# A change to a kernel

A Trainium2 kernel in raw Bass. Each change is traced through the code before it is run; then its result is given, and at the end why.

## The inputs

From the reference program:

~~~python
kernel_name = 'mk_gnn_preln_d2_gnn_r8_460af6'
~~~

The reference program's inputs, by name, type and shape:

~~~text
x: float32 [1250, 512]
src: int32 [21250]
dst: int32 [21250]
node_vec1: float32 [1250, 1]
L0_gnn_f_w1: float32 [64, 16]
L0_gnn_f_b1: float32 [16]
L0_gnn_f_w2: float32 [16, 16]
L0_gnn_f_b2: float32 [16]
L0_gnn_s1_w: float32 [4, 16, 512]
L0_gnn_s1_b: float32 [4, 512]
L0_gnn_b1_w: float32 [4, 16, 512]
L0_gnn_b1_b: float32 [4, 512]
L0_gnn_wq: float32 [4, 512, 512]
L0_gnn_bq: float32 [4, 512]
L0_gnn_wk: float32 [4, 512, 512]
L0_gnn_bk: float32 [4, 512]
L0_gnn_wv: float32 [4, 512, 512]
L0_gnn_bv: float32 [4, 512]
L0_gnn_wo: float32 [4, 512, 512]
L0_gnn_bo: float32 [4, 512]
L0_gnn_s2_w: float32 [4, 16, 512]
L0_gnn_s2_b: float32 [4, 512]
L0_gnn_b2_w: float32 [4, 16, 512]
L0_gnn_b2_b: float32 [4, 512]
L0_gnn_m_w1: float32 [4, 512, 512]
L0_gnn_m_b1: float32 [4, 512]
L0_gnn_m_w2: float32 [4, 512, 512]
L0_gnn_m_b2: float32 [4, 512]
L1_gnn_W1: float32 [512, 512]
L1_gnn_b1: float32 [512]
L1_gnn_W2: float32 [512, 512]
L1_gnn_b2: float32 [512]
~~~

## The kernel

This version passes the check below. Parts that the changes do not touch are left out, as marked.

~~~python
from contextlib import ExitStack
import concourse.bass as bass
from concourse import mybir
ALU = mybir.AluOpType
ACT = mybir.ActivationFunctionType
F32 = mybir.dt.float32
F32R = mybir.dt.float32r
F16 = mybir.dt.float16
BF16 = mybir.dt.bfloat16
I32 = mybir.dt.int32
AX_X = mybir.AxisListType.X
N = 1250
D = 512
E = 21250
L = 4
H = 4
DH = D // H
C = 16
NFREQ = 32
T = 125
NT = N // T
W = 2 * T
NC = NT // 2
KD = D // 128
EC = E // T
QUAD = 4
ECP = EC + QUAD
KC = 96
UNITS = 2 * H
EPS = 1e-5
SCALE = DH ** -0.5
BIG = 1e38
FLOOR = 1e30
MAGIC = 1.5 * 2.0 ** 23
COLS = [(0, 512), (512, 1024), (1024, N)]
PIECES = [(0, 4), (4, 8), (8, NT)]
AHEAD = 2
AHEAD_OF = "sb y yT yTp zC v_e ct ct_t ct_e bst_out bmask bdone ttr Te zt zB zct k_e Tp cnt_out q_st qg wa vt".split()
LOW_ROWS = 112
def build(nc, x, src, dst, node_vec1, f_w1, f_b1, f_w2, f_b2, s1_w, s1_b, b1_w, b1_b, wq, bq, wk, bk, wv, bv,
          wo, bo, s2_w, s2_b, b2_w, b2_b, m_w1, m_b1, m_w2, m_b2, g_W1, g_b1, g_W2, g_b2, out):
    counts_dram = nc.dram_tensor("counts_scratch", [N, N], F32, kind="Internal").ap()
    q_dram = nc.dram_tensor("q_scratch", [NC, 128, KD * W], F32, kind="Internal").ap()
    bias_dram = nc.dram_tensor("edge_bias_scratch", [N, N], F32, kind="Internal").ap()
    with ExitStack() as ctx:
        at = [(nc.sbuf_base + 31) // 32 * 32]
        def place(name, shape, dt, where):
            return nc.alloc_sbuf_tensor_at(name, shape, dt, offset=where)
        def region(nbytes):
            start = at[0]
            at[0] += (nbytes + 31) // 32 * 32
            assert at[0] <= nc.sbuf_usable_end, at[0]
            return start
        def sb(name, shape, dt=F32):
            n = 1
            for k in shape[1:]:
                n *= k
            return place(name, shape, dt, region(n * (2 if dt in (F16, BF16) else 4)))
        def sem(name):
            return ctx.enter_context(nc.semaphore(name))
# ... lines 61 to 63 left out
        V = place("V", [T, 2, NT, D], F32R, r_kv + 2 * 4 * KD * N)
        pbuf = sb("pbuf", [T, 2 * N])
        P = pbuf[:, :].rearrange("p (b n) -> p b n", b=2)
# ... lines 67 to 69 left out
        PT = place("PT", [T, 2, 2, NT, W], F32R, r_pt)
        wa = place("wa", [128, 3, 2, KD, D], F32R, r_pt)
        WV, WK, WQ = (wa[:, i] for i in range(3))
# ... lines 73 to 76 left out
        WO = wm[:, 0]
# ... lines 78 to 108 left out
        deg = sb("deg", [T, NT])
        dis = sb("dis", [T, NT])
        dis0 = sb("dis0", [T, NT])
        dis_a = sb("dis_a", [T, NT])
        dis_b = sb("dis_b", [T, NT])
        def packer(start, end):
            cur = [start]
            def pack(name, shape, dt=F32):
                here = cur[0]
                n = 1
                for k in shape[1:]:
                    n *= k
                cur[0] += (n * (2 if dt in (F16, BF16) else 4) + 31) // 32 * 32
                assert cur[0] <= end + 31, (name, cur[0] - start)
                return place(name, shape, dt, here)
            return pack
        kv_end = r_kv + 2 * 4 * (KD * N + NT * D)
        late = packer(r_kv, kv_end)
        counts = late("counts", [T, NT, N])
# ... lines 128 to 177 left out
        ps = ctx.enter_context(nc.psum_tensor("ps", [128, 8, 512], F32))
# ... lines 179 to 195 left out
        def rows(ap2):
            return ((0, LOW_ROWS), (LOW_ROWS, T))
        def settled(eng):
            eng.sem_inc(s["settled"], 1)
        @block.sync
        def _(sp):
# ... lines 202 to 215 left out
            def load_w(slot, w, name):
                sp.dma_start(slot, w.rearrange("(k p) n -> p k n", p=128)).then_inc(s[name], 16)
            def lay(w, l):
                return w[bass.ds(l, 1)].rearrange("a k n -> (a k) n") if not isinstance(l, int) else w[l]
            def row(b, l):
                return b[bass.ds(l, 1), :] if not isinstance(l, int) else b[l:l + 1, :]
            def load_attn(l, to):
                load_w(to[:, 0], lay(wv, l), "ldA")
                load_w(to[:, 1], lay(wk, l), "ldA")
                load_w(to[:, 2], lay(wq, l), "ldA")
                sp.dma_start(bvb[:, :], row(bv, l).to_broadcast([T, D])).then_inc(s["ldA"], 16)
            def load_ln(l, sw, sbias, bw, bbias):
                for q in (0, 32, 64):
                    sp.dma_start(lnw[q:q + C, 0, :], lay(sw, l)).then_inc(s["ldLN"], 16)
                    sp.dma_start(lnw[q + C:q + C + 1, 0, :], row(sbias, l)).then_inc(s["ldLN"], 16)
                    sp.dma_start(lnw[q:q + C, 1, :], lay(bw, l)).then_inc(s["ldLN"], 16)
                    sp.dma_start(lnw[q + C:q + C + 1, 1, :], row(bbias, l)).then_inc(s["ldLN"], 16)
            def load_o(l):
                load_w(WO, lay(wo, l), "ldO")
                sp.dma_start(bob[:, :], row(bo, l).to_broadcast([T, D])).then_inc(s["ldO"], 16)
            def load_m(l):
                load_w(wm[:, 1], lay(m_w1, l), "ldM")
                load_w(wm[:, 2], lay(m_w2, l), "ldM")
                sp.dma_start(b2b[:, :], row(m_b2, l).to_broadcast([T, D])).then_inc(s["ldM"], 16)
            def load_bias(g, u):
                for a, b in ((0, LOW_ROWS), (LOW_ROWS, T)):
                    start = g * W + u * T + a
                    view = bias_dram[bass.ds(start, b - a), :] if not isinstance(g, int) else bias_dram[start:start + b - a, :]
                    sp.dma_start(bt[a:b, u, :], view).then_inc(s[f"st{u}"], 16)
            def q_view(c):
                return q_dram[c] if isinstance(c, int) else q_dram[bass.ds(c, 1)].rearrange("a p n -> (a p) n")
# ... lines 247 to 249 left out
            load_ln(0, s1_w, s1_b, b1_w, b1_b)
            by_tile = [d.rearrange("(a p) m -> p a m", p=T) for d in (counts_dram, bias_dram)]
            with sp.Fori(0, NT) as t:
                sp.wait_ge(s["ct_e"], AHEAD + 3 * (t + 1))
                sp.dma_start(by_tile[0][:, :, bass.ds(t * T, T)], cblk[:, :, :]).then_inc(s["cnt_out"], 16)
                sp.wait_ge(s["bdone"], AHEAD + t + 1)
                sp.dma_start(by_tile[1][:, :, bass.ds(t * T, T)], blk_bias[:, :, :]).then_inc(s["bst_out"], 16)
# ... lines 257 to 259 left out
            def load_x(c):
                for u in range(2):
                    sp.dma_start(xs[:, u, :], x[(2 * c + u) * T:(2 * c + u + 1) * T, :]).then_inc(s["g_x"], 16)
            def layer(l, last):
                with sp.Fori(0, NC) as c:
                    sp.wait_ge(s["q_e"], KD * (l * NC + c + 1))
                    sp.dma_start(q_view(c), qc_flat).then_inc(s["q_st"], 16)
                sp.wait_ge(s["q_mm"], KD * NC * (l + 1))
                settled(sp)
                for u in range(2):
                    load_bias(0, u)
                sp.wait_ge(s["q_st"], AHEAD + 16 * NC * (l + 1))
                settled(sp)
                sp.dma_start(qc_flat, q_view(0)).then_inc(s["q_ld"], 16)
                sp.wait_ge(s["lnS"], 2 * l + 1)
                settled(sp)
                load_ln(l, s2_w, s2_b, b2_w, b2_b)
                with sp.Fori(0, NC - 1) as g:
                    G = l * NC + g
                    sp.wait_ge(s["qg"], AHEAD + H * (G + 1))
                    sp.dma_start(qc_flat, q_view(g + 1)).then_inc(s["q_ld"], 16)
                    for u in range(2):
                        sp.wait_ge(s["ttr"], AHEAD + (UNITS * G + UNITS - 1 + u))
                        load_bias(g + 1, u)
                sp.wait_ge(s["lnS"], 2 * l + 2)
                settled(sp)
                if not last:
                    load_ln(l + 1, s1_w, s1_b, b1_w, b1_b)
                sp.wait_ge(s["PV"], H * NC * (l + 1))
                settled(sp)
                if not last:
                    load_attn(l + 1, wa_raw)
                else:
                    load_w(wa_raw[:, 0], g_W1, "ldA")
                    sp.dma_start(bvb[:, :], g_b2.rearrange("(a n) -> a n", a=1).to_broadcast([T, D])).then_inc(s["ldA"], 16)
                    load_x(0)
                sp.wait_ge(s["zB"], AHEAD + (2 * NC * (l + 1)))
                settled(sp)
                if not last:
                    load_o(l + 1)
                sp.wait_ge(s["zC"], AHEAD + (2 * NC * (l + 1)))
                if not last:
                    load_m(l + 1)
                else:
                    sp.wait_ge(s["wa"], AHEAD + 3 * L + 1)
                    load_w(W2[:, :, :], g_W2, "ldG")
            with sp.Fori(0, L - 1) as l:
                layer(l, False)
            layer(L - 1, True)
            for c in range(1, NC):
                sp.wait_ge(s["g_xz"], c)
                load_x(c)
            sp.wait_ge(s["cnt_out"], AHEAD + 16 * NT)
            for t in range(NT):
                sp.dma_start(counts[:, t, :], counts_dram[t * T:(t + 1) * T, :]).then_inc(s["g_cnt"], 16)
            for t in range(NT):
                sp.wait_ge(s["g_fz"], t + 1)
                sp.dma_start(out[t * T:(t + 1) * T, :], z[:, t, :]).then_inc(s["g_out"], 16)
            sp.wait_ge(s["g_out"], 16 * NT)
        @block.gpsimd
        def _(pool):
            g = nc.gpsimd
            for name in AHEAD_OF:
                pool.sem_inc(s[name], AHEAD)
            g.memset(ident[:, :], 0.0).then_inc(s["ident"], 1)
            pool.wait_ge(s["ident"], 1)
            g.affine_select(out=ident[:, :], in_=ident[:, :], compare_op=ALU.not_equal, fill=1.0, base=0,
                            pattern=[[-1, 128]], channel_multiplier=1).then_inc(s["ident"], 1)
            g.iota(iota_i[:, :], pattern=[[1, N]], base=0, channel_multiplier=0).then_inc(s["consts"], 1)
            pool.wait_ge(s["consts"], 1)
            g.iota(low_i[:, 0:NT], pattern=[[T, NT]], base=0, channel_multiplier=0).then_inc(s["consts"], 1)
            pool.wait_ge(s["consts"], 2)
            g.iota(low_i[:, NT:NT + 1], pattern=[[0, 1]], base=0, channel_multiplier=1).then_inc(s["consts"], 1)
            pool.wait_ge(s["consts"], 3)
            g.iota(freq_i[0:NFREQ, :], pattern=[[0, 1]], base=1, channel_multiplier=1).then_inc(s["consts"], 1)
            pool.wait_ge(s["consts"], 4)
            g.iota(freq_i[NFREQ:2 * NFREQ, :], pattern=[[0, 1]], base=1, channel_multiplier=1).then_inc(s["consts"], 1)
            pool.wait_ge(s["consts"], 5)
            g.memset(offs[0:NFREQ, :], 0.0).then_inc(s["consts"], 1)
# ... lines 339 to 355 left out
            def split_wa(raw, l, i, loads=64):
                n = 3 * l + i
                pool.wait_ge(s["ldA"], 64 * l + loads)
                settled(pool)
                g.tensor_copy(wa[:, i, 0], raw[:, i]).then_inc(s["wa_hi"], 1)
                pool.wait_ge(s["wa_hi"], n + 1)
                settled(pool)
                g.tensor_tensor(wa[:, i, 1], raw[:, i], wa[:, i, 0].bitcast(F32), ALU.subtract).then_inc(s["wa"], 1)
# ... lines 364 to 367 left out
            def split_ln(i):
                pool.wait_ge(s["ldLN"], 192 * (i + 1))
                pool.wait_ge(s["sb"], AHEAD + NC * i)
                settled(pool)
                g.tensor_copy(lnS[:, :, :], lnw[:, :, :]).then_inc(s["lnhi"], 1)
                pool.wait_ge(s["lnhi"], i + 1)
                settled(pool)
                q = slice(32, 32 + C + 1)
                g.tensor_tensor(lnS[q, :, :], lnw[q, :, :], lnS[q, :, :].bitcast(F32), ALU.subtract).then_inc(s["lnS"], 1)
                pool.wait_ge(s["lnS"], i + 1)
                settled(pool)
            def cond_chunk(f, c):
                pool.wait_ge(s["sb"], AHEAD + f)
                settled(pool)
                g.tensor_copy(condc[:, :], condS[:, bass.ds(c * W, W)].bitcast(F32)).then_inc(s["condc"], 1)
# ... lines 383 to 385 left out
            with pool.Fori(0, NT) as t:
# ... lines 387 to 395 left out
                settled(pool)
                g.tensor_tensor(blk_bias[:, :, :], blk_mask[:, :, :], blk_ln[:, :, :], ALU.add).then_inc(s["bdone"], 1)
            def q_head(G, h):
                pool.wait_ge(s["q_ld"], 16 * (G + 1))
                settled(pool)
                g.tensor_copy(qg[:, 0, h, :], qc[:, h, :]).then_inc(s["qgh"], 1)
                pool.wait_ge(s["qgh"], H * G + h + 1)
                settled(pool)
                g.tensor_tensor(qg[:, 1, h, :], qc[:, h, :], qg[:, 0, h, :].bitcast(F32), ALU.subtract).then_inc(s["qg"], 1)
            def v_split(l, c):
                for u in range(2):
                    i = 2 * (l * NC + c) + u
                    pool.wait_ge(s["vt"], AHEAD + i + 1)
                    settled(pool)
                    vh = V[:, 0, bass.ds(2 * c + u, 1), :].rearrange("p a d -> p (a d)")
                    vl = V[:, 1, bass.ds(2 * c + u, 1), :].rearrange("p a d -> p (a d)")
                    g.tensor_copy(vh, ztmp[:, u, :]).then_inc(s["vhi"], 1)
                    pool.wait_ge(s["vhi"], i + 1)
                    g.tensor_tensor(vl, ztmp[:, u, :], vh.bitcast(F32), ALU.subtract).then_inc(s["v_e"], 1)
            def layer(l, last):
                with pool.Fori(0, NC - 1) as c:
                    cond_chunk(2 * NC * l + c + 1, c + 1)
                    v_split(l, c)
                pool.wait_ge(s["v_mm"], NC * (l + 1))
                settled(pool)
                q_head(l * NC, 0)
                v_split(l, NC - 1)
                for h in range(1, H):
                    q_head(l * NC, h)
                with pool.Fori(0, NC - 1) as g_:
                    G = l * NC + g_
                    for h in range(H):
                        pool.wait_ge(s["S"], UNITS * G + 2 * h + 2)
                        q_head(G + 1, h)
                split_ln(2 * l + 1)
                for c in range(NC):
                    cond_chunk(2 * NC * l + NC + c, c)
                    if c >= 2 and not (last and c > 2):
                        split_wa(wa_raw, l + 1, c - 2, 32 if last else 64)
                if not last:
                    split_ln(2 * l + 2)
                    cond_chunk(2 * NC * (l + 1), 0)
            pool.wait_ge(s["cnt_out"], AHEAD + 16 * NT)
            with pool.Fori(0, L - 1) as l:
                layer(l, False)
# ... lines 441 to 444 left out
        def _(act):
            sc = nc.scalar
            act.wait_ge(s["consts"], 14)
            act.wait_ge(s["emb_f"], 1)
            sc.activation(embT[:, :], phr[:, :], ACT.Sin, scale=6.2831850).then_inc(s["emb"], 1)
            act.wait_ge(s["emb_h"], 3)
            act.wait_ge(s["small_ld"], 16 * 5)
            sc.activation(h1T[:, :], psf[0:C, 0:N], ACT.Silu, bias=fb[:, 0:1]).then_inc(s["h1"], 1)
            sc.preload_act_table_set("natural_log_exp_and_others")
            for i, (a, b) in enumerate(COLS):
                act.wait_ge(s["cond_mm"], 3)
                sc.activation(condT[0:C, a:b], psf[0:C, 2048 + a:2048 + b], ACT.Identity, bias=fb[:, 1:2]).then_inc(s["condT"], 1)
            act.wait_ge(s["i_st"], 2)
            sc.activation(dis_a[:, :], mv_all[:, :, 1], ACT.Ln, bias=eps[:, :]).then_inc(s["i_st"], 1)
            act.wait_ge(s["i_st"], 3)
            sc.activation(dis0[:, :], dis_a[:, :], ACT.Exp, scale=-0.5).then_inc(s["i_st"], 1)
            act.wait_ge(s["i_st"], 9)
            for t in range(NT):
                sc.activation(z[:, t, :], z[:, t, :], ACT.Relu, bias=dis_b[:, t:t + 1], scale=dis[:, t:t + 1]).then_inc(s["z0"], 1)
            with act.Fori(0, NT) as t:
                act.wait_ge(s["ct_mm"], t + 1)
                act.wait_ge(s["ct_t"], AHEAD + 3 * t)
                sc.activation(ct, ps_S, ACT.Copy, accum_out=deg[:, bass.ds(t, 1)]).then_inc(s["ct"], 1)
                act.wait_ge(s["cnt_out"], AHEAD + 16 * t)
                act.wait_ge(s["bmask"], AHEAD + t)
                for p, (a, b) in enumerate(PIECES):
# ... lines 471 to 473 left out
                act.wait_ge(s["bmax"], t + 1)
                sc.activation(blk_ln[:, :, :], blk_max[:, :, :], ACT.Ln).then_inc(s["bln"], 1)
            def rsqrt0(f):
                act.wait_ge(s["stats"], f + 1)
                sc.activation(lnv[:, :], mv[:, :, 1], ACT.Ln, bias=eps[:, :]).then_inc(s["lnv"], 1)
                act.wait_ge(s["lnv"], f + 1)
                sc.activation(r0[:, :], lnv[:, :], ACT.Exp, scale=-0.5).then_inc(s["r0"], 1)
            def yT_out(f):
                for a in range(2):
                    act.wait_ge(s["yTp"], AHEAD + 2 * f + a + 1)
                    sc.activation(yT[:, 0, 2 * a:2 * a + 2].rearrange("p k n -> p (k n)"), ps_yT[:, a, 0:2 * W],
                                  ACT.Copy).then_inc(s["yThi"], 1)
            def q_out(l, c):
                act.wait_ge(s["q_st"], AHEAD + 16 * (l * NC + c))
                act.wait_ge(s["qg"], AHEAD + H * NC * l)
                for j in range(KD):
                    act.wait_ge(s["q_mm"], KD * (l * NC + c) + (j | 1) + 1)
                    sc.activation(qc[:, j, :], ps_q[:, j // 2, (j % 2) * W:(j % 2 + 1) * W], ACT.Identity,
                                  bias=cols[:, bass.ds(l * KD + j, 1)], scale=SCALE).then_inc(s["q_e"], 1)
            def k_out(l, c):
                for j in range(KD):
                    act.wait_ge(s["k_mm"], KD * (l * NC + c) + (j | 1) + 1)
                    sc.activation(kT[:, 0, j, bass.ds(c * W, W)], ps_yT[:, j // 2, (j % 2) * W:(j % 2 + 1) * W], ACT.Identity,
                                  bias=cols[:, bass.ds(l * KD + (L * KD + j), 1)]).then_inc(s["khi"], 1)
            def h_out(l, c):
                for j in range(KD):
                    act.wait_ge(s["h_mm"], KD * (l * NC + c) + (j | 1) + 1)
                    for o, name in ((hT[:, 0, j, :], "hhi"), (qc[:, j, :], "hraw")):
                        sc.activation(o, ps_q[:, j // 2, (j % 2) * W:(j % 2 + 1) * W], ACT.Relu,
                                      bias=cols[:, bass.ds(2 * L * KD + l * KD + j, 1)]).then_inc(s[name], 1)
            def split_m(l):
                act.wait_ge(s["ldM"], 48 * (l + 1))
                act.wait_ge(s["PV"], H * NC * (l + 1))
                for i in range(2):
                    sc.activation(wmS[:, i, 0], wm[:, 1 + i], ACT.Copy).then_inc(s["wm_hi"], 1)
            def exp_unit(U, u):
                act.wait_ge(s["ttr"], AHEAD + U + 1)
                if u is not None:
                    sc.activation(P[:, u, :], P[:, u, :], ACT.Exp, bias=nmx[:, u:u + 1], scale=-1.0,
                                  accum_out=den[:, u:u + 1]).then_inc(s["exp"], 1)
            def turn_out(U, h, u):
                for i, (a, b) in enumerate(PIECES):
                    act.wait_ge(s["Tp"], AHEAD + 3 * U + i + 1)
                    sc.activation(PT[:, h % 2, 0, a:b, u * T:(u + 1) * T],
                                  ps_T[0:T, i, 0:(b - a) * T].rearrange("p (t n) -> p t n", n=T), ACT.Copy).then_inc(s["Thi"], 1)
            def attn_out(G, h):
                act.wait_ge(s["PV"], H * G + h + 1)
                sc.activation(outTg[:, h, :], ps_q[:, h % 2, 0:W], ACT.Copy).then_inc(s["oT"], 1)
            def unit(G, k, last):
                turn_out(UNITS * G + k, k // 2, k % 2)
                if k + 2 < UNITS or not last:
                    exp_unit(UNITS * G + k + 2, k % 2)
            def attn_first(G, before):
                unit(G, 0, False)
                if before:
                    attn_out(G - 1, H - 1)
                unit(G, 1, False)
            def attn_rest(G, last, norm=None):
                for k in range(2, UNITS):
                    unit(G, k, last)
                    if last and k == UNITS - 1:
                        rsqrt0(norm)
                    if k % 2:
                        attn_out(G, k // 2 - 1)
            def layer(l):
                f = 2 * NC * l
                with act.Fori(0, NC - 1) as c:
                    yT_out(f + c)
                    rsqrt0(f + c + 1)
                    q_out(l, c)
                    k_out(l, c)
                yT_out(f + NC - 1)
                q_out(l, NC - 1)
                k_out(l, NC - 1)
                exp_unit(UNITS * NC * l, 0)
                exp_unit(UNITS * NC * l + 1, 1)
                attn_first(l * NC, False)
                with act.Fori(0, NC - 1) as g_:
                    attn_rest(l * NC + g_, False)
                    attn_first(l * NC + g_ + 1, True)
                f2 = 2 * NC * l + NC
                attn_rest(l * NC + NC - 1, True, f2)
                attn_out(l * NC + NC - 1, H - 1)
                split_m(l)
                with act.Fori(0, NC) as c:
                    yT_out(f2 + c)
                    rsqrt0(f2 + c + 1)
                    h_out(l, c)
            rsqrt0(0)
            with act.Fori(0, L) as l:
                layer(l)
            fg = 2 * NC * L
            yT_out(fg)
            act.wait_ge(s["g_dg"], 1)
            sc.activation(dis_a[:, :], dis_b[:, :], ACT.Ln).then_inc(s["g_dg"], 1)
            act.wait_ge(s["g_dg"], 2)
            sc.activation(dis0[:, :], dis_a[:, :], ACT.Exp, scale=-0.5).then_inc(s["g_dg"], 1)
            for c in range(1, NC):
                rsqrt0(fg + c)
                yT_out(fg + c)
            for j in range(KD):
                act.wait_ge(s["g_agd"], j + 1)
                sc.activation(aggT[:, j, :], aggT[:, j, :], ACT.Relu,
                              bias=cols[:, 3 * L * KD + j:3 * L * KD + j + 1]).then_inc(s["g_agT"], 1)
        @block.vector
        def _(dve):
            v = nc.vector
            dve.wait_ge(s["edge_ld"], 16 * 4)
            for i, r in ((0, 128), (1, EC - 128), (2, 128), (3, EC - 128)):
                e = v.tensor_copy(edge_f[0:r, i, :], edge_i[0:r, i, :])
            e.then_inc(s["edge_f"], 1)
            dve.wait_ge(s["consts"], 14)
            v.tensor_copy(low[:, :], low_i[:, :]).then_inc(s["prefix"], 1)
            v.tensor_copy(iota16[:, :], iota_i[:, :])
            v.tensor_scalar(freq[:, :], freq_i[:, :], 1.0 / 16, None, ALU.mult).then_inc(s["prefix"], 1)
            dve.wait_ge(s["prefix"], 2)
            dve.wait_ge(s["small_ld"], 16 * 5)
            v.tensor_scalar(ph[:, :], nb[:, :], freq[:, 0:1], offs[:, 0:1], ALU.mult, ALU.add).then_inc(s["emb_u"], 1)
            dve.wait_ge(s["emb_u"], 1)
            v.tensor_scalar(phr[:, :], ph[:, :], MAGIC, -MAGIC, ALU.add, ALU.add).then_inc(s["emb_r"], 1)
            dve.wait_ge(s["emb_r"], 1)
            v.tensor_tensor(phr[:, :], ph[:, :], phr[:, :], ALU.subtract).then_inc(s["emb_f"], 1)
            dve.wait_ge(s["edge_f"], 1)
            for hf, r in ((0, 128), (1, EC - 128)):
                v.tensor_reduce(mm_[0:r, hf, 0:1], edge_f[0:r, 2 + hf, :], AX_X, ALU.max)
                v.tensor_reduce(mm_[0:r, hf, 1:2], edge_f[0:r, 2 + hf, :], AX_X, ALU.min)
                v.tensor_scalar(mm_[0:r, hf, 4:5], low[0:r, NT:NT + 1], -1.0, float(ECP - 128 * hf), ALU.mult, ALU.add)
                e = v.tensor_scalar(mm_[0:r, hf, 5:6], low[0:r, NT:NT + 1], float(1 + 128 * hf), None, ALU.add)
            e.then_inc(s["rm"], 1)
            dve.wait_ge(s["rm"], 1)
            for hf, r in ((0, 128), (1, EC - 128)):
                v.tensor_scalar(mm_[0:r, hf, 2:3], mm_[0:r, hf, 1:2], float(-T), None, ALU.add)
                e = v.tensor_scalar(rel[0:r, hf, NT:2 * NT], low[0:r, 0:NT], mm_[0:r, hf, 0:1], None, ALU.is_le)
            e.then_inc(s["rel"], 1)
# ... lines 608 to 626 left out
            def tab_step(ins):
                n_tab[0] += 1
                ins.then_inc(s["tab"], 1)
                dve.wait_ge(s["tab"], n_tab[0])
            R = [rtab[:, i * NT:(i + 1) * NT] for i in range(6)]
            tab_step(v.tensor_copy(rtab[:, 0:2 * NT], ps[0:1, 5, 256:256 + 2 * NT]))
            tab_step(v.tensor_tensor(R[3], R[0], R[1], ALU.add))
            tab_step(v.tensor_scalar(R[4], R[3], float(-ECP), 1.0, ALU.add, ALU.max))
            tab_step(v.tensor_scalar(R[2], R[0], -1.0, float(ECP), ALU.mult, ALU.add))
# ... lines 636 to 661 left out
            dve.wait_ge(s["i_st"], 5)
            v.tensor_tensor(dis_b[:, :], dis_a[:, :], dis0[:, :], ALU.mult).then_inc(s["i_st"], 1)
            dve.wait_ge(s["i_st"], 6)
            v.tensor_scalar(dis_a[:, :], dis_b[:, :], -0.5, 1.5, ALU.mult, ALU.add).then_inc(s["i_st"], 1)
            dve.wait_ge(s["i_st"], 7)
            v.tensor_tensor(dis[:, :], dis_a[:, :], dis0[:, :], ALU.mult).then_inc(s["i_st"], 1)
            dve.wait_ge(s["i_st"], 8)
            v.scalar_tensor_tensor(out=dis_b[:, :], in0=mv_all[:, :, 0], scalar=-1.0, in1=dis[:, :], op0=ALU.mult,
# ... lines 670 to 683 left out
            def front_stats(f, c):
                for u in range(2):
                    e = v.bn_stats(stats[:, u, :], tile_of(c, u))
                e.then_inc(s["bn"], 1)
                dve.wait_ge(s["bn"], f + 1)
                settled(dve)
                for u in range(2):
                    e = v.bn_aggr(mv[:, u, :], stats[:, u, :])
                e.then_inc(s["stats"], 1)
            def tile_of(c, u):
                i = 2 * c + u
                return z[:, i, :] if isinstance(i, int) else z[:, bass.ds(i, 1), :].rearrange("p a d -> p (a d)")
            def front_norm(f, c):
# ... lines 697 to 702 left out
                dve.wait_ge(s["nw"], 4 * f + 2)
                v.tensor_scalar(nt_c[:, :], nt_b[:, :], -0.5, 1.5, ALU.mult, ALU.add).then_inc(s["nw"], 1)
                dve.wait_ge(s["nw"], 4 * f + 3)
                v.tensor_tensor(rstd[:, :], nt_c[:, :], r0[:, :], ALU.mult).then_inc(s["nw"], 1)
# ... lines 707 to 710 left out
            def front_mod(f):
                dve.wait_ge(s["sb"], AHEAD + f + 1)
                dve.wait_ge(s["xn"], f + 1)
                dve.wait_ge(s["yTp"], AHEAD + 2 * f)
                for u in range(2):
                    e = v.scalar_tensor_tensor(out=y[:, u, :], in0=ps_sb[:, u, 0, :], scalar=1.0, in1=xn[:, u, :],
                                               op0=ALU.add, op1=ALU.mult)
                e.then_inc(s["ysc"], 1)
                dve.wait_ge(s["ysc"], f + 1)
                for u in range(2):
                    e = v.tensor_tensor(y[:, u, :], y[:, u, :], ps_sb[:, u, 1, :], ALU.add)
                e.then_inc(s["y"], 1)
            def yT_low(f):
                for a in range(2):
                    dve.wait_ge(s["yThi"], 2 * f + a + 1)
                    v.tensor_tensor(yT[:, 1, 2 * a:2 * a + 2].rearrange("p k n -> p (k n)"), ps_yT[:, a, 0:2 * W],
                                    yT[:, 0, 2 * a:2 * a + 2].bitcast(F32).rearrange("p k n -> p (k n)"),
                                    ALU.subtract).then_inc(s["yT"], 1)
            def h_low(l, c):
                for j in range(KD):
                    dve.wait_ge(s["hraw"], KD * (l * NC + c) + j + 1)
                    v.tensor_tensor(hT[:, 1, j, :], qc[:, j, :], hT[:, 0, j, :].bitcast(F32), ALU.subtract).then_inc(s["h_e"], 1)
            def split_m(l, i):
                dve.wait_ge(s["wm_hi"], 2 * l + i + 1)
                v.tensor_tensor(wmS[:, i, 1], wm[:, 1 + i], wmS[:, i, 0].bitcast(F32), ALU.subtract).then_inc(s["wmS"], 1)
            def k_out(l, c):
                for j in range(KD):
                    dve.wait_ge(s["khi"], KD * (l * NC + c) + (j | 1) + 1)
                    v.scalar_tensor_tensor(out=kT[:, 1, j, bass.ds(c * W, W)], in0=ps_yT[:, j // 2, (j % 2) * W:(j % 2 + 1) * W],
                                           scalar=cols[:, bass.ds(l * KD + (L * KD + j), 1)],
                                           in1=kT[:, 0, j, bass.ds(c * W, W)].bitcast(F32), op0=ALU.add,
                                           op1=ALU.subtract).then_inc(s["k_e"], 1)
            def v_out(l, c):
                dve.wait_ge(s["ldA"], 64 * (l + 1))
                dve.wait_ge(s["v_mm"], l * NC + c + 1)
                dve.wait_ge(s["v_e"], AHEAD + 2 * (l * NC + c))
                for u in range(2):
                    v.tensor_tensor(ztmp[:, u, :], ps_q[0:T, u, :], bvb[:, :], ALU.add).then_inc(s["vt"], 1)
            def score_max(G, U, u, first):
                dve.wait_ge(s["S"], U + 1)
                dve.wait_ge(s[f"st{u}"], 32 * (G + 1))
                if not first:
                    dve.wait_ge(s["Tp"], AHEAD + (3 * (U - 1)))
                settled(dve)
                v.tensor_tensor_reduce(out=P[:, u, :], in0=ps_S, in1=bt[:, u, :], scale=-1.0, scalar=FLOOR,
                                       op0=ALU.add, op1=ALU.min, accum_out=nmx[:, u:u + 1]).then_inc(s["ttr"], 1)
            def normalise(U, u):
                dve.wait_ge(s["exp"], U + 1)
                v.tensor_scalar(dmx[:, u:u + 1], den[:, u:u + 1], 1e-30, None, ALU.max).then_inc(s["dmx"], 1)
                dve.wait_ge(s["dmx"], U + 1)
                v.reciprocal(rden[:, u:u + 1], dmx[:, u:u + 1]).then_inc(s["rden"], 1)
                dve.wait_ge(s["rden"], U + 1)
                v.tensor_scalar(P[:, u, :], P[:, u, :], rden[:, u:u + 1], None, ALU.mult).then_inc(s["P"], 1)
            def turn_low(U, h, u):
                for i, (a, b) in enumerate(PIECES):
                    dve.wait_ge(s["Thi"], 3 * U + i + 1)
                    o = PT[:, h % 2, :, a:b, u * T:(u + 1) * T]
                    v.tensor_tensor(o[:, 1], ps_T[0:T, i, 0:(b - a) * T].rearrange("p (t n) -> p t n", n=T),
                                    o[:, 0].bitcast(F32), ALU.subtract).then_inc(s["Te"], 1)
            def attn_add(l, g_):
                dve.wait_ge(s["ldO"], 32 * (l + 1))
                G = l * NC + g_
                for u in range(2):
                    dve.wait_ge(s["wo_mm"], 2 * G + u + 1)
                    v.tensor_tensor(ztmp[:, u, :], ps_q[0:T, u, :], bob[:, :], ALU.add).then_inc(s["zt"], 1)
                for u in range(2):
                    dve.wait_ge(s["zt"], AHEAD + 2 * G + u + 1)
                    v.tensor_tensor(tile_of(g_, u), tile_of(g_, u), ztmp[:, u, :], ALU.add).then_inc(s["zB"], 1)
            def mlp_add(l, c):
                dve.wait_ge(s["ldM"], 48 * (l + 1))
                a = l * NC + c
                for u in range(2):
                    dve.wait_ge(s["o_mm"], 2 * a + u + 1)
                    v.tensor_tensor(ztmp[:, u, :], ps_q[0:T, u, :], b2b[:, :], ALU.add).then_inc(s["zct"], 1)
                    if u == 0:
                        yT_low(2 * NC * l + NC + c + 1)
                for u in range(2):
                    dve.wait_ge(s["zct"], AHEAD + 2 * a + u + 1)
                    v.tensor_tensor(tile_of(c, u), tile_of(c, u), ztmp[:, u, :], ALU.add).then_inc(s["zC"], 1)
            def unit(G, k, last):
                n = k + 2
                if n < UNITS or not last:
                    score_max(G + n // UNITS, UNITS * G + n, n % 2, False)
                turn_low(UNITS * G + k, k // 2, k % 2)
                if n < UNITS or not last:
                    normalise(UNITS * G + n, n % 2)
            def attn_first(l, g_, before):
                for k in range(2):
                    unit(l * NC + g_, k, False)
                if before:
                    attn_add(l, g_ - 1)
            def attn_rest(l, g_, last):
                for k in range(2, UNITS):
                    unit(l * NC + g_, k, last)
            def front_relu(c):
                f = 2 * NC * L + c
                dve.wait_ge(s["g_x"], 32 * (c + 1))
                v.tensor_tensor(z[:, 2 * c:2 * c + 2, :], z[:, 2 * c:2 * c + 2, :], xs[:, :, :], ALU.add).then_inc(s["g_xz"], 1)
                dve.wait_ge(s["g_xz"], c + 1)
                front_stats(f, c)
                front_norm(f, c)
                dve.wait_ge(s["xn"], f + 1)
                dve.wait_ge(s["yTp"], AHEAD + 2 * f)
                v.tensor_scalar(y, xn, 0.0, None, ALU.max).then_inc(s["y"], 1)
            def layer(l, last):
                f = 2 * NC * l
                dve.wait_ge(s["zC"], AHEAD + f)
                settled(dve)
                with dve.Fori(0, NC - 1) as c:
                    front_stats(f + c + 1, c + 1)
                    front_norm(f + c + 1, c + 1)
                    k_out(l, c)
                    front_mod(f + c + 1)
                    v_out(l, c)
                    yT_low(f + c + 1)
                k_out(l, NC - 1)
                v_out(l, NC - 1)
                for u in range(2):
                    score_max(l * NC, UNITS * NC * l + u, u, True)
                for u in range(2):
                    normalise(UNITS * NC * l + u, u)
                attn_first(l, 0, False)
                with dve.Fori(0, NC - 1) as g_:
                    attn_rest(l, g_, False)
                    attn_first(l, g_ + 1, True)
                attn_rest(l, NC - 1, True)
                f2 = 2 * NC * l + NC
                dve.wait_ge(s["zB"], AHEAD + f + 2 * (NC - 1))
                dve.wait_ge(s["Tp"], AHEAD + 3 * UNITS * NC * (l + 1))
                front_stats(f2, 0)
                front_norm(f2, 0)
                front_mod(f2)
                split_m(l, 0)
                attn_add(l, NC - 1)
                yT_low(f2)
                split_m(l, 1)
                dve.wait_ge(s["zB"], AHEAD + f + 2 * NC)
                settled(dve)
                with dve.Fori(0, NC - 1) as c:
                    front_stats(f2 + c + 1, c + 1)
                    front_norm(f2 + c + 1, c + 1)
                    h_low(l, c)
                    front_mod(f2 + c + 1)
                    mlp_add(l, c)
                dve.wait_ge(s["zC"], AHEAD + f + 2 * (NC - 1))
                if last:
                    front_relu(0)
                    h_low(l, NC - 1)
                else:
                    front_stats(f2 + NC, 0)
                    front_norm(f2 + NC, 0)
                    h_low(l, NC - 1)
                    front_mod(f2 + NC)
                mlp_add(l, NC - 1)
            dve.wait_ge(s["z0"], NT)
            dve.wait_ge(s["ct_t"], AHEAD + 3 * NT)
            front_stats(0, 0)
            front_norm(0, 0)
            front_mod(0)
            yT_low(0)
            with dve.Fori(0, L - 1) as l:
                layer(l, False)
            layer(L - 1, True)
            v.tensor_scalar(dis_b[:, :], deg[:, :], 1.0, None, ALU.add).then_inc(s["g_dg"], 1)
            dve.wait_ge(s["g_dg"], 3)
            v.tensor_tensor(dis_a[:, :], dis_b[:, :], dis0[:, :], ALU.mult).then_inc(s["g_dg"], 1)
            dve.wait_ge(s["g_dg"], 4)
            v.tensor_tensor(dis_a[:, :], dis_a[:, :], dis0[:, :], ALU.mult).then_inc(s["g_dg"], 1)
            dve.wait_ge(s["g_dg"], 5)
            v.tensor_scalar(dis_b[:, :], dis_a[:, :], -0.5, 1.5, ALU.mult, ALU.add).then_inc(s["g_dg"], 1)
            dve.wait_ge(s["g_dg"], 6)
            v.tensor_tensor(dis[:, :], dis_b[:, :], dis0[:, :], ALU.mult).then_inc(s["g_dg"], 1)
            dve.wait_ge(s["g_dg"], 7)
            fg = 2 * NC * L
            dve.wait_ge(s["zC"], AHEAD + fg)
            for c in range(NC):
                if c + 1 < NC:
                    front_relu(c + 1)
                for u in range(2):
                    dve.wait_ge(s["g_hs_mm"], 2 * c + u + 1)
                    v.tensor_scalar(hs[:, 2 * c + u, :], ps_q[0:T, u, :], dis[:, 2 * c + u:2 * c + u + 1], None,
                                    ALU.mult).then_inc(s["g_hs"], 1)
                if c + 1 < NC:
                    yT_low(fg + c + 1)
            dve.wait_ge(s["wa"], AHEAD + 3 * L + 1)
            for t in range(NT):
                e = v.tensor_scalar(diags[:, t * T:(t + 1) * T], ident[0:T, 0:T], dis[:, t:t + 1], None, ALU.mult)
            e.then_inc(s["g_diag"], 1)
            dve.wait_ge(s["g_cnt"], 16 * NT)
            for t in range(NT):
                e = v.tensor_tensor(counts[:, t, t * T:(t + 1) * T], counts[:, t, t * T:(t + 1) * T], ident[0:T, 0:T], ALU.add)
            e.then_inc(s["g_A"], 1)
            dve.wait_ge(s["g_bc"], 1)
            v.tensor_copy(disb[:, :], psf[:, 0:N]).then_inc(s["g_disb"], 1)
            dve.wait_ge(s["g_disb"], 1)
            for j in range(KD):
                dve.wait_ge(s["g_ag"], j + 1)
                o = 1536 * (j % 2)
                v.tensor_tensor(aggT[:, j, :], psf[:, o:o + N], disb[:, :], ALU.mult).then_inc(s["g_agd"], 1)
            for t in range(NT):
                dve.wait_ge(s["g_hs_mm"], NT + t + 1)
                v.tensor_scalar(hs[:, t, :], ps_q[0:T, t % 2, :], dis[:, t:t + 1], None, ALU.mult).then_inc(s["g_hs"], 1)
            for t in range(NT):
                dve.wait_ge(s["g_ft"], t + 1)
                v.scalar_tensor_tensor(out=ztmp[:, t % 2, :], in0=ps[0:T, t % 2, :], scalar=dis[:, t:t + 1], in1=bvb[:, :],
                                       op0=ALU.mult, op1=ALU.add).then_inc(s["g_fin"], 1)
                dve.wait_ge(s["g_fin"], t + 1)
                v.tensor_tensor(z[:, t, :], z[:, t, :], ztmp[:, t % 2, :], ALU.add).then_inc(s["g_fz"], 1)
        @block.tensor
        def _(pe):
# ... lines 921 to 939 left out
            for a, b in COLS:
                mm(psf[0:C, a:b], fw1[:, :], embT[:, a:b], start=True, stop=True).then_inc(s["emb_h"], 1)
            pe.wait_ge(s["h1"], 1)
            pe.wait_ge(s["cols"], 1)
            pe.wait_ge(s["tabi"], 1)
            pe.wait_ge(s["edgeT"], 1)
            for a, b in COLS:
                mm(psf[0:C, 2048 + a:2048 + b], fw2[:, :], h1T[:, a:b], start=True, stop=True).then_inc(s["cond_mm"], 1)
            pe.wait_ge(s["consts"], 14)
            pe.wait_ge(s["condT"], 3)
            mm(ps[0:T, 7, :], zeros16[:, 0:T], zeros16[:, :], start=True, stop=True).then_inc(s["oh_used"], QUAD)
            with pe.Fori(0, NT) as t:
                quads = pe.value_load(tab[0:1, bass.ds(t + NT, 1)], min_val=1, max_val=EC // QUAD + 1)
# ... lines 953 to 973 left out
            def product(out_, lhs, rhs, start, stop):
                for i, (a, b) in enumerate(((0, 0), (0, 1), (1, 0))):
                    e = mm(out_, lhs(a), rhs(b), start=start and i == 0, stop=stop and i == 2)
                return e
            def scale_bias(f, i):
                pe.wait_ge(s["condc"], f + 1)
                pe.wait_ge(s["lnS"], i + 1)
                pe.wait_ge(s["y"], AHEAD + f)
                for u in range(2):
                    for a in range(2):
                        e = mm(ps_sb[:, u, a, :], condc[:, u * T:(u + 1) * T], lnS[:, a, :], start=True, stop=True)
                e.then_inc(s["sb"], 1)
            def turn_y(f, k_e=None):
                pe.wait_ge(s["y"], AHEAD + f + 1)
                pe.wait_ge(s["yT"], AHEAD + 2 * f)
                if k_e is not None:
                    pe.wait_ge(s["k_e"], AHEAD + k_e)
                for k in range(KD):
                    for u in range(2):
                        o = (k % 2) * W + u * T
                        e = turn(ps_yT[:, k // 2, o:o + T], y[:, u, k * 128:(k + 1) * 128], ident[0:T, 0:T])
                    if k % 2:
                        e.then_inc(s["yTp"], 1)
            def features(out_banks, w, rhs, name, f=None, free=None):
                for j in range(KD):
                    if free is not None and j % 2 == 0:
                        pe.wait_ge(s[free[0]], AHEAD + free[1] - 1 + j // 2)
                    for k in range(KD):
                        if f is not None and j == 0 and k % 2 == 0:
                            pe.wait_ge(s["yT"], AHEAD + 2 * f + k // 2 + 1)
                        e = product(out_banks[:, j // 2, (j % 2) * W:(j % 2 + 1) * W], lambda i: w[:, i, k, j * 128:(j + 1) * 128],
                                    lambda i: rhs[:, i, k, :], k == 0, k == KD - 1)
                    e.then_inc(s[name], 1)
            def nodes(u, lhs, w, blocks=None):
                for k in range(KD):
                    if blocks is not None:
                        pe.wait_ge(s["h_e"], blocks + k + 1)
                    e = product(ps_q[0:T, u, :], lambda i: lhs[:, i, k, u * T:(u + 1) * T], lambda i: w[:, i, k, :],
                                k == 0, k == KD - 1)
                return e
# ... lines 1014 to 1026 left out
            def mlp(l, c, next_norm):
                a, f = l * NC + c, 2 * NC * l + NC + c
                pe.wait_ge(s["wmS"], 2 * l + 1)
                features(ps_q, wmS[:, 0], yT, "h_mm", f, ("zct", 2 * a))
                if next_norm is not None:
                    scale_bias(f + 1, next_norm)
                pe.wait_ge(s["hraw"], KD * a + 2)
                pe.wait_ge(s["wmS"], 2 * l + 2)
                nodes(0, hT, wmS[:, 1], KD * a).then_inc(s["o_mm"], 1)
                turn_y(f + 1)
                pe.wait_ge(s["hraw"], KD * (a + 1))
                nodes(1, hT, wmS[:, 1]).then_inc(s["o_mm"], 1)
            def scores(G, U, h, u):
                pe.wait_ge(s["qg"], AHEAD + (H * G + h + 1))
                pe.wait_ge(s["ttr"], AHEAD + U)
                for a, b in COLS:
                    e = product(psf[0:T, a:b], lambda i: qg[:, i, h, u * T:(u + 1) * T], lambda i: kT[:, i, h, a:b], True, True)
                e.then_inc(s["S"], 1)
            def turn_probs(U, u):
                pe.wait_ge(s["P"], U + 1)
                pe.wait_ge(s["Te"], AHEAD + 3 * U)
                for p, (a, b) in enumerate(PIECES):
                    for m in range(a, b):
                        e = turn(ps_T[0:T, p, (m - a) * T:(m - a + 1) * T], P[:, u, m * T:(m + 1) * T], ident[0:T, 0:T])
                    e.then_inc(s["Tp"], 1)
            def attend(G, h, part):
# ... lines 1053 to 1062 left out
                if part != 0:
                    e.then_inc(s["PV"], 1)
            def unit(G, k, last):
                n = k + 2
                if n < UNITS or not last:
                    scores(G + n // UNITS, UNITS * G + n, n % UNITS // 2, n % 2)
                turn_probs(UNITS * G + k, k % 2)
            def attn_first(G, before):
                for k in range(2):
                    unit(G, k, False)
                    if before and k == 0:
                        attend(G - 1, H - 1, 2)
                    elif before:
                        attn_project(G - 1)
            def attn_rest(G, last):
                for k in range(2, UNITS):
                    unit(G, k, last)
                    attend(G, k // 2 - 1, k % 2)
            def attn_project(G):
                pe.wait_ge(s["oT"], H * (G + 1))
                for u in range(2):
                    for k in range(KD):
                        e = mm(ps_q[0:T, u, :], outTg[:, k, u * T:(u + 1) * T], WO[:, k, :], start=(k == 0), stop=(k == KD - 1))
                    e.then_inc(s["wo_mm"], 1)
            def layer(l, last):
                pe.wait_ge(s["zct"], AHEAD + 2 * NC * l)
                settled(pe)
                with pe.Fori(0, NC - 1) as c:
                    project(l, c, True)
                project(l, NC - 1, False)
                pe.wait_ge(s["k_e"], AHEAD + KD * NC * (l + 1))
                for u in range(2):
                    scores(l * NC, UNITS * NC * l + u, 0, u)
                pe.wait_ge(s["v_e"], AHEAD + 2 * NC * (l + 1))
                settled(pe)
                attn_first(l * NC, False)
                pe.wait_ge(s["ldO"], 32 * (l + 1))
                settled(pe)
                with pe.Fori(0, NC - 1) as g_:
                    attn_rest(l * NC + g_, False)
                    attn_first(l * NC + g_ + 1, True)
                attn_rest(l * NC + NC - 1, True)
                pe.wait_ge(s["ttr"], AHEAD + UNITS * NC * (l + 1))
                pe.wait_ge(s["Te"], AHEAD + 3 * UNITS * NC * (l + 1))
                scale_bias(2 * NC * l + NC, 2 * l + 1)
                attend(l * NC + NC - 1, H - 1, 2)
                attn_project(l * NC + NC - 1)
                turn_y(2 * NC * l + NC)
                pe.wait_ge(s["zt"], AHEAD + 2 * NC * (l + 1))
                settled(pe)
                with pe.Fori(0, NC - 1) as c:
                    mlp(l, c, 2 * l + 1)
                mlp(l, NC - 1, None if last else 2 * l + 2)
# ... lines 1116 to 1124 left out
            for c in range(NC):
                pe.wait_ge(s["yT"], AHEAD + 2 * (fg + c + 1))
                pe.wait_ge(s["g_hs"], 2 * c)
                for u in range(2):
# ... lines 1129 to 1163 left out
_P = "L0_gnn_"
_INS = ["x", "src", "dst", "node_vec1"] + [_P + n for n in (
    "f_w1 f_b1 f_w2 f_b2 s1_w s1_b b1_w b1_b wq bq wk bk wv bv wo bo s2_w s2_b b2_w b2_b m_w1 m_b1 m_w2 m_b2").split()] + [
    "L1_gnn_W1", "L1_gnn_b1", "L1_gnn_W2", "L1_gnn_b2"]
def kernel(**inputs):
# ... lines 1169 to 1174 left out
    for name in _INS:
        a = _np.ascontiguousarray(inputs[name])
        arrays[f"in_{name}_dram"] = a
        args.append(nc.dram_tensor(f"in_{name}_dram", a.shape, _mybir.dt.from_np(a.dtype), kind="ExternalInput").ap())
    args.append(nc.dram_tensor("out_0_dram", (N, D), F32, kind="ExternalOutput").ap())
# ... lines 1180 to 1183 left out
~~~

## The check

Each version is built for the chip and then run in the instruction-level simulator with its race detector on. The run must end, and the outputs must be finite and agree with the reference within bounds. A version can fail by a data race, a semaphore race, a deadlock, NaN or inf, wrong values, a read of memory that it has not written, or a refusal by the build. The simulator fills memory that was never written with NaN and refuses most reads of bytes that still belong to an earlier tile.

## Change 1, to the kernel above

~~~diff
--- before.py
+++ after.py
@@ -306,12 +306,16 @@
             with sp.Fori(0, L - 1) as l:
                 layer(l, False)
             layer(L - 1, True)
+            sp.wait_ge(s["cnt_out"], AHEAD + 16 * NT)
+            loaded = 0
             for c in range(1, NC):
                 sp.wait_ge(s["g_xz"], c)
                 load_x(c)
-            sp.wait_ge(s["cnt_out"], AHEAD + 16 * NT)
-            for t in range(NT):
-                sp.dma_start(counts[:, t, :], counts_dram[t * T:(t + 1) * T, :]).then_inc(s["g_cnt"], 16)
+                if c == 1:
+                    sp.wait_ge(s["o_mm"], 2 * NC * L)
+                while loaded < min(NT, 3 * c):
+                    sp.dma_start(counts[:, loaded, :], counts_dram[loaded * T:(loaded + 1) * T, :]).then_inc(s["g_cnt"], 16)
+                    loaded += 1
             for t in range(NT):
                 sp.wait_ge(s["g_fz"], t + 1)
                 sp.dma_start(out[t * T:(t + 1) * T, :], z[:, t, :]).then_inc(s["g_out"], 16)
@@ -535,7 +539,12 @@
                         rsqrt0(norm)
                     if k % 2:
                         attn_out(G, k // 2 - 1)
-            def layer(l):
+            def degrees():
+                act.wait_ge(s["g_dg"], 1)
+                sc.activation(dis_a[:, :], dis_b[:, :], ACT.Ln).then_inc(s["g_dg"], 1)
+                act.wait_ge(s["g_dg"], 2)
+                sc.activation(dis0[:, :], dis_a[:, :], ACT.Exp, scale=-0.5).then_inc(s["g_dg"], 1)
+            def layer(l, last):
                 f = 2 * NC * l
                 with act.Fori(0, NC - 1) as c:
                     yT_out(f + c)
@@ -545,6 +554,8 @@
                 yT_out(f + NC - 1)
                 q_out(l, NC - 1)
                 k_out(l, NC - 1)
+                if last:
+                    degrees()
                 exp_unit(UNITS * NC * l, 0)
                 exp_unit(UNITS * NC * l + 1, 1)
                 attn_first(l * NC, False)
@@ -560,14 +571,11 @@
                     rsqrt0(f2 + c + 1)
                     h_out(l, c)
             rsqrt0(0)
-            with act.Fori(0, L) as l:
-                layer(l)
+            with act.Fori(0, L - 1) as l:
+                layer(l, False)
+            layer(L - 1, True)
             fg = 2 * NC * L
             yT_out(fg)
-            act.wait_ge(s["g_dg"], 1)
-            sc.activation(dis_a[:, :], dis_b[:, :], ACT.Ln).then_inc(s["g_dg"], 1)
-            act.wait_ge(s["g_dg"], 2)
-            sc.activation(dis0[:, :], dis_a[:, :], ACT.Exp, scale=-0.5).then_inc(s["g_dg"], 1)
             for c in range(1, NC):
                 rsqrt0(fg + c)
                 yT_out(fg + c)
@@ -812,6 +820,17 @@
                 dve.wait_ge(s["xn"], f + 1)
                 dve.wait_ge(s["yTp"], AHEAD + 2 * f)
                 v.tensor_scalar(y, xn, 0.0, None, ALU.max).then_inc(s["y"], 1)
+            def degrees():
+                v.tensor_scalar(dis_b[:, :], deg[:, :], 1.0, None, ALU.add).then_inc(s["g_dg"], 1)
+                dve.wait_ge(s["g_dg"], 3)
+                v.tensor_tensor(dis_a[:, :], dis_b[:, :], dis0[:, :], ALU.mult).then_inc(s["g_dg"], 1)
+                dve.wait_ge(s["g_dg"], 4)
+                v.tensor_tensor(dis_a[:, :], dis_a[:, :], dis0[:, :], ALU.mult).then_inc(s["g_dg"], 1)
+                dve.wait_ge(s["g_dg"], 5)
+                v.tensor_scalar(dis_b[:, :], dis_a[:, :], -0.5, 1.5, ALU.mult, ALU.add).then_inc(s["g_dg"], 1)
+                dve.wait_ge(s["g_dg"], 6)
+                v.tensor_tensor(dis[:, :], dis_b[:, :], dis0[:, :], ALU.mult).then_inc(s["g_dg"], 1)
+                dve.wait_ge(s["g_dg"], 7)
             def layer(l, last):
                 f = 2 * NC * l
                 dve.wait_ge(s["zC"], AHEAD + f)
@@ -825,6 +844,8 @@
                     yT_low(f + c + 1)
                 k_out(l, NC - 1)
                 v_out(l, NC - 1)
+                if last:
+                    degrees()
                 for u in range(2):
                     score_max(l * NC, UNITS * NC * l + u, u, True)
                 for u in range(2):
@@ -871,16 +892,6 @@
             with dve.Fori(0, L - 1) as l:
                 layer(l, False)
             layer(L - 1, True)
-            v.tensor_scalar(dis_b[:, :], deg[:, :], 1.0, None, ALU.add).then_inc(s["g_dg"], 1)
-            dve.wait_ge(s["g_dg"], 3)
-            v.tensor_tensor(dis_a[:, :], dis_b[:, :], dis0[:, :], ALU.mult).then_inc(s["g_dg"], 1)
-            dve.wait_ge(s["g_dg"], 4)
-            v.tensor_tensor(dis_a[:, :], dis_a[:, :], dis0[:, :], ALU.mult).then_inc(s["g_dg"], 1)
-            dve.wait_ge(s["g_dg"], 5)
-            v.tensor_scalar(dis_b[:, :], dis_a[:, :], -0.5, 1.5, ALU.mult, ALU.add).then_inc(s["g_dg"], 1)
-            dve.wait_ge(s["g_dg"], 6)
-            v.tensor_tensor(dis[:, :], dis_b[:, :], dis0[:, :], ALU.mult).then_inc(s["g_dg"], 1)
-            dve.wait_ge(s["g_dg"], 7)
             fg = 2 * NC * L
             dve.wait_ge(s["zC"], AHEAD + fg)
             for c in range(NC):
~~~

### Trace

**Step 1. Hunks in order.**
- Sync tail: the `cnt_out` wait moves ahead of the `load_x` loop. The ten `counts` loads are spread over c = 1..4, with an added `o_mm` wait at c == 1. Touches `counts` (SBUF at `r_kv`), `counts_dram`, `xs`, `g_cnt`.
- Scalar: Ln and Exp of the degrees become `degrees()`; `layer` takes `last`.
- Scalar: `degrees()` is called after `k_out(l, NC - 1)` when last.
- Scalar: the loop over L becomes a loop over L-1 plus `layer(L - 1, True)`; the old tail pair goes.
- Vector: `degrees()` is defined, called after `v_out(l, NC - 1)` when last, and removed from the tail. Touches `deg`, `dis`, `dis0`, `dis_a`, `dis_b`, `g_dg`.

**Step 2. Trip count of the counts loads.** NC = 5, NT = 10. c=1 loads 0..2, c=2 loads 3..5, c=3 loads 6..8, and c=4 has min(10, 12) = 10, so it loads 9. That is ten loads, so `g_cnt` ends at 160. The only printed wait is `dve.wait_ge(s["g_cnt"], 16 * NT)` = 160, the full sum. The Trainium skill's DMA page warns that partial counts on a shared semaphore do not say which transfer landed; only the full total is used here.

**Step 3. Is `counts_dram` complete before the read?** Its stores are the ten DMAs incrementing `cnt_out` by 16 each, over an initial 2. The moved wait asks for 2 + 160 = 162 and still precedes every load. RAW on DRAM is closed by `sp.wait_ge(s["cnt_out"], AHEAD + 16 * NT)`.

**Step 4. What lived under `counts`?** `counts` takes 10*1250*4 = 50000 bytes from `r_kv`. The K/V region is 2*4*(5000+5120) = 80960 bytes, so `counts` covers kT and some of V. PE reads of these finish by PV = H*NC*L = 80, which sync awaits in `layer(L - 1, True)`. The placements of `wmS`, `hT` and `wa_raw` are left out, and they may also sit here, since `split_m` waits for PV before writing `wmS`. Could their last readers still be running?
- `wmS` and `hT`: the last reader is `nodes(1, hT, wmS[:, 1])` for c = 4, raising `o_mm` to 2*5*4 = 40. The new wait asks for exactly 40. Both operands' writers precede it: PE waits on `wmS`, `h_e` and `hraw`.
- Sync had also passed `s["zC"] >= AHEAD + 40`, whose last adds follow `o_mm` 40 on Vector.
- `wa_raw[:, 0]`: Pool's split raises `wa` to AHEAD + 3L + 1, which sync awaits before loading W2, ahead of this code.

So every attention or MLP occupant of that region is finished before the first load.

**Step 5. What is newly overlapped?** Formerly the loads followed `g_xz` >= 4 and `load_x(4)`; now the first follow `g_xz` >= 1. Buffers busy in that window include `xs`, `y`, `xn`, `yT`, `hs`, `z`, `wa`, W2 and `ztmp`. Could one share bytes with `counts`? Their addresses are partly unprinted. However, Vector's `front_relu(4)` reads `xs` after `g_x` 160, then works through `y`, `yT` and `hs`, while the old loads could already be in flight with nothing ordering them apart. The baseline passes the race detector, so an overlap with any of these would already have been reported. The new window holds the same per-c buffers with smaller c. `hs` tiles for c = 0..2 are read later by aggregation alongside `counts`, so they must be disjoint. No buffer is found that is used only for small c.

**Step 6. Can sync stall?** At c=1: `g_xz` >= 1 comes from `front_relu(0)`, inside Vector's last layer. `load_x(1)` is issued before the `o_mm` wait, and `o_mm` = 40 is already implied by the earlier `zC` wait. At c=2, `g_xz` >= 2 needs Vector's `front_relu(1)`, which needs `g_x` 64, supplied by `load_x(1)`. c=4 waits for `g_xz` 4, from `front_relu(3)` after `load_x(3)`. Nothing in this chain needs `g_cnt`. `xs` is overwritten only after the add that reads it has signalled `g_xz`.

**Step 7. Do the two `degrees()` calls meet?** Vector arrives after `k_out(3, 4)`, which needs `khi` = 4*19 + 4 = 80, so Scalar has issued and completed its last `k_out`; Scalar's next work is `degrees()`. Scalar waits `g_dg` >= 1. Vector gets there after `v_out(3, 4)`, needing `v_mm` 20 and `v_e` AHEAD + 38. The latter comes from Pool's `v_split` of c = 3, fed by `vt` that Vector has already raised. `project` is partly left out, yet its remaining inputs, printed `yT`, `k_e` and the scalar drains, need nothing after `degrees()`. Then Vector 1, Scalar 2 and 3, Vector 4, 5, 6, 7: each increment follows the previous wait, so no wait can be met by a wrong increment.

**Step 8. Hazards on the dis tiles.** `deg`, `dis`, `dis0`, `dis_a`, `dis_b` are separate `sb` allocations. `deg` is finished before Vector's `ct_t` >= AHEAD + 30 wait. Scalar's initial Relu reads of `dis` and `dis_b` end at `z0` = 10, awaited by Vector before the layers. Printed layer code uses `mv`, `lnv`, `r0`, `rstd`, never these; part of `front_norm` is left out. Within `degrees`, Vector overwrites `dis_b` after `g_dg` 5, behind Scalar's Ln read at 2, and overwrites `dis_a` after 3, behind the Exp read. `dis_a` in place is written after wait 4. The final `dis` is covered by wait 7, before any `hs` use.

**Step 9. Peeled Scalar layer.** With l = 3 as an integer, `bass.ds(l * KD + j, 1)` is a constant slice, and `bass.ds(c * W, W)` with c = 4 is constant too. Vector's peeled last layer already issues both forms. Values continue: `f` = 30, `rsqrt0(f2 + c + 1)` ends at 40, and `yT_out(fg)` uses 40. The tail starts at `rsqrt0(41)`. Each activation occurs once. Ln and Exp are both in the preloaded `natural_log_exp_and_others`, which the skill's ScalarE page lists as holding both, so Exp on P afterwards finds its function.

**Step 10. Weighing.** No fault is found. The riskiest new access is the early DMA into `counts` at `r_kv`, over possible `wmS`/`hT` bytes; it is closed by `sp.wait_ge(s["o_mm"], 2 * NC * L)` and the preceding `zC` wait. The residual doubt is unprinted placements and `front_norm`. The forecast is a pass.

Verdict before the run: it passes the check (chance of passing: 90 in 100).

### Result

The version passed the check. It also gave the right result on a Trainium2 chip.

## Why change 1 passed

A near version deadlocked:

~~~text
DeadlockException: Deadlock detected!
simulate(): machine quiescent with 12 timeline(s) still parked — deadlock:
  Core 0: DVE waits for ACT, ACT waits for DVE.
  The program has branches, so an instruction said to be still to come may never run.
  Core 0: DVE is stuck at I-3796 (TensorTensor, kernel.py:731): yThi (Sem196) is 60 and must be >= 61. ACT I-1968 (Activation, kernel.py:488) would add 1, but comes 5 instructions after I-1953, where ACT is stuck; 15 more instructions would add to it.
[cut]
~~~

From that version to this one (the hunks that bear on the fault; 2 others are left out):

~~~diff
--- before.py
+++ after.py
@@ -550,4 +555,6 @@
                 q_out(l, NC - 1)
                 k_out(l, NC - 1)
+                if last:
+                    degrees()
                 exp_unit(UNITS * NC * l, 0)
                 exp_unit(UNITS * NC * l + 1, 1)
@@ -566,10 +573,6 @@
             rsqrt0(0)
             with act.Fori(0, L - 1) as l:
-                layer(l)
-            act.wait_ge(s["g_dg"], 1)
-            sc.activation(dis_a[:, :], dis_b[:, :], ACT.Ln).then_inc(s["g_dg"], 1)
-            act.wait_ge(s["g_dg"], 2)
-            sc.activation(dis0[:, :], dis_a[:, :], ACT.Exp, scale=-0.5).then_inc(s["g_dg"], 1)
-            layer(L - 1)
+                layer(l, False)
+            layer(L - 1, True)
             fg = 2 * NC * L
             yT_out(fg)
@@ -831,4 +845,6 @@
                 k_out(l, NC - 1)
                 v_out(l, NC - 1)
+                if last:
+                    degrees()
                 for u in range(2):
                     score_max(l * NC, UNITS * NC * l + u, u, True)
@@ -876,14 +892,4 @@
             with dve.Fori(0, L - 1) as l:
                 layer(l, False)
-            v.tensor_scalar(dis_b[:, :], deg[:, :], 1.0, None, ALU.add).then_inc(s["g_dg"], 1)
-            dve.wait_ge(s["g_dg"], 3)
-            v.tensor_tensor(dis_a[:, :], dis_b[:, :], dis0[:, :], ALU.mult).then_inc(s["g_dg"], 1)
-            dve.wait_ge(s["g_dg"], 4)
-            v.tensor_tensor(dis_a[:, :], dis_a[:, :], dis0[:, :], ALU.mult).then_inc(s["g_dg"], 1)
-            dve.wait_ge(s["g_dg"], 5)
-            v.tensor_scalar(dis_b[:, :], dis_a[:, :], -0.5, 1.5, ALU.mult, ALU.add).then_inc(s["g_dg"], 1)
-            dve.wait_ge(s["g_dg"], 6)
-            v.tensor_tensor(dis[:, :], dis_b[:, :], dis0[:, :], ALU.mult).then_inc(s["g_dg"], 1)
-            dve.wait_ge(s["g_dg"], 7)
             layer(L - 1, True)
             fg = 2 * NC * L
~~~

The easiest break is the two-way handshake on `g_dg`: Scalar waits for 1 and Vector waits for 3. Layers overlap across their nominal border. Vector's `mlp_add(2, 4)` calls `yT_low(30)`, which waits for `yThi` >= 61, while Scalar issues `yT_out(30)` only as the first call of its layer 3.

The near version put Scalar's `act.wait_ge(s["g_dg"], 1)` before `layer(L - 1)`. Vector's first increment came only after its layer 2 ended. The message shows this: DVE has `yThi` at 60, needs 61, and ACT's I-1968 lies behind the stuck I-1953. I-1953 is likely the `g_dg` wait; the message does not print it.

Here Scalar calls `degrees()` after `k_out(l, NC - 1)`. By then it has issued `yT_out(30)` to `yT_out(34)`, so `yThi` can reach 70. Vector's last `yT_low` before its own `degrees()` is f = 34, which needs 70. Its `k_out(3, 4)` needs `khi` 80, also raised before Scalar's call. The rule comes from the code and the message: what each engine needs to reach the meeting point must stand before the other's wait.

The early `counts` loads are held behind `o_mm` >= 40 and `cnt_out` >= 162.

The trace in hindsight. The forecast was right. Step 7 decided it: `khi` 80, `v_mm` 20 and `v_e` AHEAD + 38 all recount. It did not write out the `yThi` pair, 70 needed and 70 raised, which is where the near version broke, and step 10 ranked the `counts` load as the riskier place. Step 4 rested on unprinted placements of `wmS`, `hT` and `wa_raw`, step 5 on unprinted addresses and aggregation code, step 7 on the partly left out `project`, and step 8 on `front_norm`. The pass settles these for the simulator, and the chip run gave the right result.

To carry over. When a two-engine handshake moves into a software-pipelined layer, list the semaphores each engine must pass to reach it and check that the other raises them before its own wait, including work for the next layer issued at the end of the previous one.
